# A change to a kernel

A Trainium2 kernel in raw Bass. Each change is traced through the code before it is run; then its result is given, and at the end why.

## The inputs

From the reference program:

~~~python
kernel_name = 'mk_prb_d1_jaxref_r8_197b30'
_drawn_inputs = setup_inputs
def setup_inputs(seed: int=0):
    np.random.seed(seed)
    _w = jnp.asarray
    def _L0_attn_setup():
        import jax, jax.numpy as jnp
        import numpy as np
        import math
        HIDDEN = 128
        HEADS = 16
        HEAD_DIM = HIDDEN // HEADS
        key = jax.random.key(seed)
        ks = jax.random.split(key, 7)
        B, S = (2, 256)
        scale = 1.0 / math.sqrt(HIDDEN)
        return {'x': jax.random.normal(ks[0], (B, S, HIDDEN), dtype=jnp.float32), 'Wq': jax.random.normal(ks[1], (HIDDEN, HIDDEN), dtype=jnp.float32) * scale, 'Wk': jax.random.normal(ks[2], (HIDDEN, HIDDEN), dtype=jnp.float32) * scale, 'Wv': jax.random.normal(ks[3], (HIDDEN, HIDDEN), dtype=jnp.float32) * scale, 'Wo': jax.random.normal(ks[4], (HIDDEN, HIDDEN), dtype=jnp.float32) * scale, 'quantum_phase': jax.random.normal(ks[5], (HEADS, HEAD_DIM), dtype=jnp.float32), 'quantum_amplitude': jnp.ones((HEADS, HEAD_DIM), dtype=jnp.float32)}
    _L0_attn_in = _L0_attn_setup()
    def _L0_ffn_setup():
        import jax, jax.numpy as jnp
        import numpy as np
        TOP_K = 2
        key = jax.random.key(seed)
        k1, k2, k3, k4 = jax.random.split(key, 4)
        B, S, H, F, E = (2, 256, 128, 352, 8)
        hidden_states = jax.random.normal(k1, (B, S, H), dtype=jnp.float32)
        wqkv = jax.random.normal(k2, (3 * E, H), dtype=jnp.float32) * 0.02
        w1 = jax.random.normal(k3, (E, 2 * F, H), dtype=jnp.float32) * 0.02
        w2 = jax.random.normal(k4, (E, H, F), dtype=jnp.float32) * 0.02
        return {'hidden_states': hidden_states, 'wqkv': wqkv, 'w1': w1, 'w2': w2}
    _L0_ffn_in = _L0_ffn_setup()
    _d = {'L0_attn_x': _L0_attn_in['x'], 'L0_attn_Wq': _L0_attn_in['Wq'], 'L0_attn_Wk': _L0_attn_in['Wk'], 'L0_attn_Wv': _L0_attn_in['Wv'], 'L0_attn_Wo': _L0_attn_in['Wo'], 'L0_attn_quantum_phase': _L0_attn_in['quantum_phase'], 'L0_attn_quantum_amplitude': _L0_attn_in['quantum_amplitude'], 'L0_ffn_wqkv': _L0_ffn_in['wqkv'], 'L0_ffn_w1': _L0_ffn_in['w1'], 'L0_ffn_w2': _L0_ffn_in['w2']}
    _x0 = _d['L0_attn_x']
    _d['L0_attn_x'] = jax.random.normal(jax.random.fold_in(jax.random.key(seed), 1), (1, 2048, 128), dtype=_x0.dtype)
    del _x0
    return _d
def setup_inputs(seed=0):
    import zlib
    import numpy as np
    out = dict(_drawn_inputs(seed))
    spreads = {'L0_attn_quantum_amplitude': (1.0, 0.6)}
    factors = {'L0_attn_Wq': 3.564,
     'L0_attn_Wk': 3.18,
     'L0_attn_quantum_phase': 3.175,
     'L0_ffn_wqkv': 8.0,
     'L0_ffn_w1': 8.0,
     'L0_ffn_w2': 8.0}
    for name, (base, spread) in spreads.items():
        noise = np.random.default_rng([zlib.crc32(name.encode()), seed]).standard_normal(out[name].shape)
        drawn = base * np.exp(spread * noise) if base else spread * noise
        out[name] = jnp.asarray(drawn.astype(out[name].dtype))
    for name, factor in factors.items():
        out[name] = (out[name] * factor).astype(out[name].dtype)
    return out
~~~

## The kernel

This version passes the check below. Parts that the changes do not touch are left out, as marked.

~~~python
from contextlib import ExitStack
import numpy as np
import concourse.bass as bass
from concourse import mybir
F32 = mybir.dt.float32
BF16 = mybir.dt.bfloat16
F16 = mybir.dt.float16
ALU = mybir.AluOpType
ACT = mybir.ActivationFunctionType
AX = mybir.AxisListType.X
P = 128
S = 2048
DM = 128
H = 16
D = 8
E = 8
F = 352
NT = S // P
CW = 512
NC = S // CW
FCH = [(0, 128), (128, 128), (256, 96)]
NF = len(FCH)
TILES = (2 * S + E * (P - 1)) // P
GROUP = 4
GROUPS = -(-TILES // GROUP)
ROW_PAIRS = -(-TILES // 2)
FP = NF * P
WITH_PLACE = DM + 4
ROWS = 2 * D
KQ = 1 + 3 * ROWS
HALF = S // 2
LARGE_GROUP, SMALL_GROUP = 3, 2
RING = LARGE_GROUP + SMALL_GROUP
PROBS = 3 * RING
PER_HEAD = NT * NC
SCORE_TILES = H * PER_HEAD
QUADS = PER_HEAD // NC
HALVES = 2
HW = CW // HALVES
SCORE_GROUPS = 2 * (SCORE_TILES // RING) + -(-(SCORE_TILES % RING) // LARGE_GROUP)
ROUNDS = -(-SCORE_TILES // RING)
SIDE_BANK = 5
FIRST_BANKS = (4, SIDE_BANK)
O_BANKS = (6, 7)
EXACT = 2
PLAIN = H - EXACT
JOBS = EXACT * NT * 2
FIRST_JOB_HEAD = 4
JOBS_A_HEAD = 8
JOB_QUAD = 4
PAIR_EXP_AT = 0
TOP_EXP_AT = 7
RANK_AT = 7
GATES_AT = 8
SECOND_AT = 23
EXPERTS_AT = 37
SCATTER_AT = 11
ROUNDS_A_TILE = 4
LATE_AT = 10
LATE = 2 * (16 - 12)
ROTATIONS = 12 + LATE
PARTS_AT = (15, 18)
SQUARES_AT = (20, 21)
STAGE_AT = 28
FIRST_NORMALISED = 7
HALF_HEADS = H // 2
EARLY = HALF_HEADS - EXACT
EXACT_AT = 156
ADD_AT = 12
ISQ8 = float(1.0 / np.sqrt(D))
TWO_PI = 2.0 * np.pi
PI_A = 6.28125
PI_B = float(np.float32(2.0 ** -20 * np.floor((TWO_PI - PI_A) * 2.0 ** 20)))
PI_C = float(TWO_PI - PI_A - PI_B)
ROUND = 12582912.0
PI_DOWN = 3.1415925
LOWEST = -3.0e38
EPS = 1e-5
PROJ_BANKS = (2, 3, 0, 1, 2, 3, 0, 1, 2, 3, 0, 1)
SUM_BANKS = (4, 6, 5, 0)
SPREAD = 4.3
ROOT_GUESS = float(0x5F3759DF)
ROOT_STEPS = 2
LEAST = float(np.exp(-62.0))
MOST = 1e33
ONES = 3
STAGES = 4
OPERAND = 64.0
SHIFT_STEP = 2048.0
TO_SHIFT = OPERAND * OPERAND / SHIFT_STEP
ABOVE = 30.0 / ISQ8 * TO_SHIFT
def build(nc, x, Wq, Wk, Wv, Wo, phase, amp, wqkv, w1, w2, ident_in, desc_in, cs_in, sel_in, tri_in, below_in, count_in, heads_in, earlier_in, of_head_in, places_in, out):
    scratch = nc.dram_tensor("qk_parts", [2, H, 2, ROWS, S], F16, kind="Internal").ap()
    shift_rows = nc.dram_tensor("shift_rows", [H, S], F16, kind="Internal").ap()
    kept_x = nc.dram_tensor("kept_x", [P, S], F32, kind="Internal").ap()
    whole = nc.dram_tensor("whole_qk", [2, H, ROWS, S], F32, kind="Internal").ap()
    slots_x = nc.dram_tensor("slots_x", [GROUPS * GROUP * P, WITH_PLACE], F32, kind="Internal").ap()
    results = nc.dram_tensor("results", [2 * S + TILES * P, DM], F32, kind="Internal").ap()
    tiles_x = slots_x.rearrange("(n p) d -> p n d", p=P)
    results_v = results[0:2 * S, :].rearrange("(t p r) d -> p t r d", p=P, r=2)
    x_v = x.rearrange("a (t p) d -> p (a t) d", p=P)
    out_v = out.rearrange("a (t p) d -> p (a t) d", p=P)
    with ExitStack() as ctx:
        def sb(name, shape, dt):
            return ctx.enter_context(nc.sbuf_tensor(name, shape, dt))
        def sem(name):
            return ctx.enter_context(nc.semaphore(name))
        acc = sb("acc", [P, NT, DM], F32)
        xnT = sb("xnT", [P, S + 1], F32)
        big = sb("big", [P, 4, S], F32)
        whole_rotated = [big[:, i, :] for i in range(4)]
        probs = big[:].rearrange("p a n -> p (a n)").rearrange("p (a n) -> p a n", n=CW)
        store = sb("store", [P, 10 * S], F16)
        parts = store[:, 0:8 * S].rearrange("p (a b n) -> p a b n", a=4, b=2)
        attn = xnT[:, 0:S].rearrange("p (t d) -> p t d", d=DM)
        parts_f32 = store[:].bitcast(F32)
        gathered = parts_f32[:, 3 * S:5 * S].rearrange("p (t r d) -> p t r d", r=2, d=DM)
        total = gathered[:, :, 0, :]
        staged = parts_f32[:, 0:STAGES * (2 * F + FP)].rearrange("p (a n) -> p a n", a=STAGES)
        w1_of = [staged[:, i, 0:2 * F] for i in range(STAGES)]
        w2_of = [staged[:, i, 2 * F:2 * F + FP].rearrange("p (f h) -> p f h", h=DM) for i in range(STAGES)]
        whole_x = parts_f32[:, 0:S]
        paired_x = parts_f32[:, 4 * S:5 * S]
        cs = sb("cs", [P, S], F32)
        hidT = cs[:, 0:2 * FP].rearrange("p (a f s) -> p a f s", a=2, f=NF)
        turned_gate = cs[:, 2 * FP:4 * FP].rearrange("p (a n) -> p a n", a=2)
        xg = cs[:, 4 * FP:4 * FP + 4 * DM].rearrange("p (a d) -> p a d", a=4)
        ident = sb("ident", [P, P], F32)
        desc = sb("desc", [P, E], F32)
        sel = sb("sel", [P, 8], F32)
        sel16 = sb("sel16", [P, 2, 8], BF16)
        square_sum = sb("square_sum", [P, 4], F32)
        square_kept = sb("square_kept", [P, 2], F32)
        ones = sb("ones", [P, P], F32)
        mean_square = sb("mean_square", [P, NT, H], F32)
        roots = sb("roots", [P, 4, NT, HALF_HEADS], F32)
        x_bits, root_bits = (roots[:, i, :, :].bitcast(mybir.dt.int32) for i in range(2))
        of_head = sb("of_head", [P, H], F32)
        squared_w = sb("squared_w", [P, 2, DM], F32)
        reach = sb("reach", [P, 3], F32)
        heads = sb("heads_h", [1, H], F32)
        earlier = sb("earlier_h", [1, H, H], F32)
        chosen = sb("chosen_h", [1, 2, HALF_HEADS], F32)
        rank = sb("rank", [1, 3, H], F32)
        rank_pairs = sb("rank_pairs", [1, 3, H, H], F32)
        head_order = sb("head_order", [1, H], mybir.dt.int32)
        weight_sums = sb("weight_sums", [P, H, NT], F32)
        in_range = sb("in_range", [P, 2, H * NT], F32)
        fine = sb("fine", [P, 1], F32)
        missing = sb("missing", [1, 1], F32)
        again = sb("again", [1, 1], mybir.dt.int32)
        other = sb("other", [P, H, NT], F32)
        wmat = sb("wmat", [P, 4, DM], F32)
        wo_mod = sb("wo_mod", [P, DM], F32)
        wqkv_sb = sb("wqkv_sb", [3 * E, DM], F32)
        wqkvT = sb("wqkvT", [P, 3 * E], F32)
        stats = sb("stats", [P, NT, 6], F32)
        mv = sb("mv", [P, NT, 2], F32)
        ve = sb("ve", [P, 4, NT], F32)
        rstd = sb("rstd", [P, NT], F32)
        ang = sb("ang", [P, 8, 3], F32)
        mod = sb("mod", [P, 3], F32)
        mod_up = sb("mod_up", [P, 2], F32)
        mix = sb("mix", [P, NT, 3 * E], F32)
        pair = sb("pair", [P, NT, E, E], F32)
        gate = sb("gate", [P, 8, NT, E], F32)
        top = sb("top", [P, 8, NT], F32)
        before_t = sb("before_t", [P, 2, 8 + NT, E], F32)
        warm = sb("warm", [P, 1], F32)
        tokens = sb("tokens", [P, E], F32)
        slot_of = gate[:, 3, :, :]
        tri = sb("tri", [P, P], F32)
        below = sb("below", [P, E, E], F32)
        count = sb("count", [1, TILES, E], F32)
        tiles_of = sb("tiles_of", [P, 6, E], F32)
        before = sb("before", [P, E, E], F32)
        ended = sb("ended", [1, TILES, E], F32)
        owner = sb("owner", [1, 2, TILES], F32)
        expert_of = sb("expert_of", [1, TILES], mybir.dt.int32)
        slot_f = sb("slot_f", [P, 2, NT], F32)
        places = sb("places_h", [P, NT + 2 * TILES], F32)
        carried = sb("carried", [P, TILES, 4], F32)
        choice = sb("choice", [P, 5, TILES], F32)
        weight_of = sb("weight_of", [P, TILES], F32)
        row_of = sb("row_of", [P, TILES], mybir.dt.uint32)
        slot = sb("slot", [P, 2, NT], mybir.dt.uint32)
        second = sb("second", [P, 2, S], F32)
        rotated = whole_rotated[0:2] + [second[:, i, :] for i in range(2)]
        squares = [big[:, 2 + i, 0:S // 2].bitcast(BF16) for i in range(2)]
        squares += [rotated[i][:, 0:S // 2].bitcast(BF16) for i in range(2, 4)]
        xgT = sb("xgT", [P, 2, P], F32)
        y = sb("y", [P, 4, DM], F32)
        vaug = sb("vaug", [P, H, NT, D + 1], F32)
        vh = sb("vh", [P, 2, NT, 32], F32)
        qa = [sb(f"qa{i}", [P, S], F16) for i in range(2)]
        ka = sb("ka", [P, 2 + EXACT, HALF], F16)
        m4 = sb("m4", [P, EXACT * NT, 2], F32)
        mx = sb("mx", [P, EXACT * NT], F32)
        shift = sb("shift", [P, 2, P], F16)
        exact_shift = sb("exact_shift", [EXACT * NT, P], F16)
        osb = sb("osb", [P, CW], F32)
        osbT = sb("osbT", [P, CW], F32)
        turned = osbT[:].rearrange("p (t d) -> p t d", d=32)
        rden = sb("rden", [P, NT, 1], F32)
        whole_q = second[0:1 + ROWS, 0, :]
        whole_k = second[0:1 + ROWS, 1, :]
        whole_mx = sb("whole_mx", [P, NT], F32)
        whole_shift = sb("whole_shift", [NT, P], F32)
        attnT = sb("attnT", [P, NT * WITH_PLACE], F32)
        xn_placed = attnT[:].rearrange("p (t d) -> p t d", d=WITH_PLACE)
        xn = xn_placed[:, :, 0:DM]
        qe = attnT[:, 0:S].bitcast(F16).rearrange("p (a n) -> p a n", a=EXACT)
        ps = ctx.enter_context(nc.psum_tensor("ps", [P, 8, CW], F32))
        x_in = [sem(f"x_in{i}") for i in range(4)]
        ident_ld, const_ld, wmat_ld, phase_ld, cs_ld = (sem(n) for n in ("ident_ld", "const_ld", "wmat_ld", "phase_ld", "cs_ld"))
        route_ld, head_ld = sem("route_ld"), sem("head_ld")
        dve_step, var_ready, sd_ready, xn_ready = (sem(n) for n in ("dve_step", "var_ready", "sd_ready", "xn_ready"))
        xt_ps, xt_ready, wrap_ready = (sem(n) for n in ("xt_ps", "xt_ready", "wrap_ready"))
        ang_ready, sin_ready, mod_ready = (sem(n) for n in ("ang_ready", "sin_ready", "mod_ready"))
        wqkv_ps, wqkv_ready, mix_ps = (sem(n) for n in ("wqkv_ps", "wqkv_ready", "mix_ps"))
        gexp_in, gexp_out = (sem(n) for n in ("gexp_in", "gexp_out"))
        chosen_ready, rank_ps, slot_ready, owner_ready, zeros_ready, rows_ready, zeros_wr, scattered = (
            sem(n) for n in ("chosen_ready", "rank_ps", "slot_ready", "owner_ready", "zeros_ready", "rows_ready", "zeros_wr", "scattered"))
        norm_parts, kmean_ready = sem("norm_parts"), sem("kmean_ready")
        proj_ps, rot_ready, v_ps, v_ready, ones_ready = (sem(n) for n in ("proj_ps", "rot_ready", "v_ps", "v_ready", "ones_ready"))
        x_kept, paired_ready = sem("x_kept"), sem("paired_ready")
        hi_ready, parts_ready, scratch_wr = (sem(n) for n in ("hi_ready", "parts_ready", "scratch_wr"))
        square_ps, square_ready, other_ready, order_ready = (
            sem(n) for n in ("square_ps", "square_ready", "other_ready", "order_ready"))
        squared_ready, norms_ps, reach_ready, reach_ps, reach_row = (
            sem(n) for n in ("squared_ready", "norms_ps", "reach_ready", "reach_ps", "reach_row"))
        other_ps, shift_ready, shift_wr = (sem(n) for n in ("other_ps", "shift_ready", "shift_wr"))
        sums_kept, fine_ready, fine_ps, again_ready = (sem(n) for n in ("sums_kept", "fine_ready", "fine_ps", "again_ready"))
        xg_ld = [sem(f"xg_ld{half}") for half in range(2)]
        y_wr = [sem(f"y_wr{i}") for i in range(4)]
        placed, carried_ld, rows_of_ready, results_ld = (sem(n) for n in ("placed", "carried_ld", "rows_of_ready", "results_ld"))
        xgT_ready, a_ready, g_ready, gate_ready, a_taken = (
            sem(n) for n in ("xgT_ready", "a_ready", "g_ready", "gate_ready", "a_taken"))
        hidT_ready, y_ready, y_copied, y_added = (
            sem(n) for n in ("hidT_ready", "y_ready", "y_copied", "y_added"))
        staged_ld = [sem(f"staged_ld{i}") for i in range(STAGES)]
        aug_ld = [sem(f"aug_ld{i}") for i in range(2)]
        exact_ld, exact_shift_ld = sem("exact_ld"), sem("exact_shift_ld")
        score_ready, exp_done, pv_done, vh_ready = (sem(n) for n in ("score_ready", "exp_done", "pv_done", "vh_ready"))
        m_ready, m_reduced, mx_ready, mxT_ready, exact_shift_ready = (
            sem(n) for n in ("m_ready", "m_reduced", "mx_ready", "mxT_ready", "exact_shift_ready"))
        o_copied, o_turned, rden_ready, attn_ready = (sem(n) for n in ("o_copied", "o_turned", "rden_ready", "attn_ready"))
        whole_ld, whole_wr, whole_cs, whole_x_ld = (sem(n) for n in ("whole_ld", "whole_wr", "whole_cs", "whole_x_ld"))
        w_proj, w_rot, w_rows, w_max, w_taken, w_mx, w_mxT, w_shift, w_shift_ld = (
            sem(n) for n in ("w_proj", "w_rot", "w_rows", "w_max", "w_taken", "w_mx", "w_mxT", "w_shift", "w_shift_ld"))
        w_score, w_exp, w_pv, w_out, w_turned, w_rden, w_head = (
            sem(n) for n in ("w_score", "w_exp", "w_pv", "w_out", "w_turned", "w_rden", "w_head"))
        at_ps, at_ready, fin_ps, fin_ready, out_wr, wo_ready = (
            sem(n) for n in ("at_ps", "at_ready", "fin_ps", "fin_ready", "out_wr", "wo_ready"))
        block = ctx.enter_context(nc.Block())
        def after(eng, signal, value):
            if not (isinstance(value, int) and value <= 0):
                eng.wait_ge(signal, value)
        def first_of(g):
            return min(RING * (g // 2) + LARGE_GROUP * (g % 2), SCORE_TILES)
        def group_tiles(g):
            return range(first_of(g), first_of(g + 1))
        def bank_of(n):
            return n % RING
        def prob_of(n):
            return n % PROBS
        def tile_at(n):
            p, r = n // PER_HEAD, n % PER_HEAD
            s = r % 8
            return p, r // 8, s if s < NC else s - NC ^ 1, r % 2
        def tiles_of_quad(q):
            return range(NC * q, NC * q + NC)
        def groups_for(n):
            whole, rest = divmod(n, RING)
            return 2 * whole + -(-rest // LARGE_GROUP)
        def quads_for(n):
            return (n - 1) // NC + 1
        def job_in(half, k):
            r, i = k // NT, k % NT
            return r, i, half
        def near_keys(ap, i):
            first = (i - 2 + i % 2) // 2 % 4
            blocks = ap.rearrange("p (a n) -> p a n", n=2 * P)
            return blocks[:, 0::3, :] if first == 3 else blocks[:, first:first + 2, :]
        def jobs_before(p):
            return min(max(p - FIRST_JOB_HEAD, 0) * JOBS_A_HEAD, JOBS)
        def expert_step(r):
            m, step = divmod(r - EXPERTS_AT, ROUNDS_A_TILE)
            return (m, step) if 0 <= m <= TILES and step < 3 else (None, None)
        def result_round(m):
            return EXPERTS_AT + ROUNDS_A_TILE * (m + 1)
# ... lines 292 to 309 left out
        def quads_in(pieces):
            return [u // HALVES for u in pieces if u % HALVES == HALVES - 1]
        def groups_of_round(r):
            return range(2 * r, min(2 * r + 2, SCORE_GROUPS))
        def load_operands(eng, h, q, k, half, loaded):
            def one(ap):
                return ap.rearrange("o a r n -> (o a r) n")
# ... lines 317 to 322 left out
        def run_again(eng):
            eng.wait_ge(again_ready, 1)
            return eng.If(eng.value_load(again[0:1, 0:1], min_val=0, max_val=H * S) != 0)
# ... lines 326 to 344 left out
            def store_part(i, part):
                if part == 0:
                    sp.wait_ge(hi_ready, i + 1)
                else:
                    sp.wait_ge(parts_ready, i + 1)
                g, which = i // 2, i % 2
                sp.dma_start(scratch[which, 8 * g:8 * g + 8, part, :, :].rearrange("h r n -> r h n"),
                             parts[:, i, part, :]).then_inc(scratch_wr, 16)
            def load_shift(p, h, half):
                sp.dma_start(qa[p % 2][64 * half:64 * half + 1, :], shift_rows[bass.ds(h, 1), :]).then_inc(aug_ld[p % 2], 16)
# ... lines 355 to 373 left out
            def load_results():
                for i in range(4):
                    sp.wait_ge(y_wr[i], -(-(TILES - i) // 4) * 16)
                for q in range(4):
                    sp.dma_start(gathered[:, 4 * q:4 * q + 4, :, :], results_v[:, 4 * q:4 * q + 4, :, :]).then_inc(results_ld, 16)
            def load_exact_shifts():
                sp.wait_ge(exact_shift_ready, 1)
                for r in range(EXACT):
                    for half in range(2):
                        sp.dma_start(qe[64 * half:64 * half + 1, r, :].rearrange("o (t p) -> o t p", p=P),
                                     exact_shift[NT * r:NT * r + NT, :]).then_inc(exact_shift_ld, 16)
# ... lines 385 to 395 left out
            def store_shifts(g):
                sp.wait_ge(shift_ready, g + 1)
                sp.dma_start(shift_rows[HALF_HEADS * g:HALF_HEADS * g + HALF_HEADS, :].rearrange("h (t p) -> (h t) p", p=P),
                             shift[:, g, :]).then_inc(shift_wr, 16)
# ... lines 400 to 475 left out
        def _(pool):
# ... lines 477 to 479 left out
            nc.gpsimd.memset(before_t[:], 0.0).then_inc(ones_ready, 1)
            nc.gpsimd.memset(ones[:], 1.0).then_inc(ones_ready, 1)
            pool.wait_ge(wmat_ld, 4 * 16)
            nc.gpsimd.tensor_tensor(squared_w[:], wmat[:, 0:2, :], wmat[:, 0:2, :], ALU.mult).then_inc(squared_ready, 1)
# ... lines 484 to 490 left out
            def head_values(p):
                if p == EARLY:
                    pool.wait_ge(order_ready, 2)
                h = pool.value_load(head_order[0:1, p:p + 1], min_val=0, max_val=H - 1)
                nc.gpsimd.tensor_copy(vh[:, p % 2, :, 0:D + 1], vaug[:, bass.ds(h, 1), :, :].rearrange("p o t d -> p (o t) d")).then_inc(vh_ready, 1)
            def scatter_result(m):
                if m == 0:
                    pool.wait_ge(rows_of_ready, 1)
                pool.wait_ge(y_copied, m + 1)
                nc.gpsimd.indirect_dma_start(results, bass.IndirectOffsetOnAxis(ap=row_of[:, m:m + 1], axis=0),
                                             y[:, m % 4, :], None).then_inc(y_wr[m % 4], 16)
# ... lines 502 to 510 left out
            def scatter_rows(j):
                r, t = j // NT, j % NT
                nc.gpsimd.indirect_dma_start(slots_x, bass.IndirectOffsetOnAxis(ap=slot[:, r, t:t + 1], axis=0),
                                             xn_placed[:, t, :], None).then_inc(scattered, 16)
# ... lines 515 to 545 left out
            def values(q):
                act.wait_ge(v_ps, q + 1)
                nc.scalar.copy(vaug[:, :, 4 * q:4 * q + 4, 0:D],
                               ps[:, 6 + q % 2, :].rearrange("p (t h d) -> p h t d", t=4, h=H)).then_inc(v_ready, 1)
            def high_part(i):
                act.wait_ge(rot_ready, 4 * (i + 1))
                nc.scalar.copy(parts[:, i, 0, :], rotated[i]).then_inc(hi_ready, 1)
            def square(i):
                act.wait_ge(hi_ready, i + 1)
                nc.scalar.activation(squares[i], parts[:, i, 0, :], ACT.Square, scale=1.0 / OPERAND,
                                     accum_out=square_sum[:, i:i + 1]).then_inc(norm_parts, 1)
            def other_of_first():
                act.wait_ge(square_ready, 1)
                nc.scalar.activation(other[:, 0:HALF_HEADS, :].rearrange("p h t -> p t h"), mean_square[:, :, 0:HALF_HEADS], ACT.Sqrt,
                                     scale=SPREAD * SPREAD).then_inc(other_ready, 1)
# ... lines 561 to 576 left out
            def gate_of(m):
                act.wait_ge(a_ready, m + 1)
                after(act, hidT_ready, m - 1)
                nc.scalar.activation(turned_gate[:, m % 2, :], ps[:, SIDE_BANK, 0:FP], ACT.Tanh, scale=0.5).then_inc(gate_ready, 1)
            def weights(g):
                tiles = group_tiles(g)
                act.wait_ge(score_ready, g + 1)
                if tiles[-1] >= PROBS:
                    act.wait_ge(pv_done, quads_for(tiles[-1] - PROBS + 1) * HALVES)
                nc.scalar.activation(probs[:, prob_of(tiles[0]):prob_of(tiles[-1]) + 1, :],
                                     ps[:, bank_of(tiles[0]):bank_of(tiles[-1]) + 1, :],
                                     ACT.Exp, scale=ISQ8 / (OPERAND * OPERAND)).then_inc(exp_done, 1)
            def project(r):
                for q in range(4):
                    act.wait_ge(at_ps, 4 * r + q + 1)
                    nc.scalar.copy(attnT[:, 0:S].rearrange("p (c b j) -> p b c j", c=NC, j=32)[:, 4 * q:4 * q + 4, :, :],
                                   ps[:, q, :].rearrange("p (b c j) -> p b c j", b=4, c=NC)).then_inc(at_ready, 1)
# ... lines 594 to 613 left out
        def _(dve):
            chain = [0]
            def then(ins):
                chain[0] += 1
                ins.then_inc(dve_step, 1)
                dve.wait_ge(dve_step, chain[0])
# ... lines 620 to 652 left out
            def rest(i):
                if i >= 2:
                    nc.vector.tensor_copy(parts[:, i, 0, :], rotated[i]).then_inc(hi_ready, 1)
                dve.wait_ge(hi_ready, i + 1)
                nc.vector.tensor_tensor(parts[:, i, 1, :], rotated[i], parts[:, i, 0, :], ALU.subtract).then_inc(parts_ready, 1)
            def rotate(n):
                i, c = n // NC, n % NC
                dve.wait_ge(proj_ps, n + 1)
                nc.vector.scalar_tensor_tensor(rotated[i][:, CW * c:CW * c + CW], ps[:, PROJ_BANKS[n], :], mod_up[:, i // 2:i // 2 + 1],
                                               cs[:, CW * c:CW * c + CW], ALU.mult, ALU.mult).then_inc(rot_ready, 1)
            def rotate_late(j):
                n, side = 12 + j // 2, j % 2
                i, first = n // NC, CW * (n % NC) + HW * side
                dve.wait_ge(proj_ps, 12 + j + 1)
                nc.vector.scalar_tensor_tensor(rotated[i][:, first:first + HW], ps[:, SIDE_BANK, HW * side:HW * side + HW], mod_up[:, i // 2:i // 2 + 1],
                                               cs[:, first:first + HW], ALU.mult, ALU.mult).then_inc(rot_ready, 1)
            def square_late(i):
                dve.wait_ge(parts_ready, i + 1)
                then(nc.vector.scalar_tensor_tensor(squares[i], parts[:, i, 0, :], 1.0 / (OPERAND * OPERAND), parts[:, i, 0, :], ALU.mult, ALU.mult,
                                                    accum_out=square_sum[:, i:i + 1]))
                nc.vector.tensor_copy(square_kept[:, i - 2:i - 1], square_sum[:, i:i + 1]).then_inc(norm_parts, 1)
# ... lines 674 to 685 left out
            def key_weights(g):
                dve.wait_ge(const_ld, 3 * 16)
                dve.wait_ge(norm_parts, 2 * g + 2)
                nc.vector.tensor_scalar(sel16[:, g, :], sel[:], (square_sum[:, 1:2], square_kept[:, 1:2])[g], 1.0 / S,
                                        ALU.mult, ALU.mult).then_inc(kmean_ready, 1)
            def mean_squares(g):
                heads_of = slice(HALF_HEADS * g, HALF_HEADS * g + HALF_HEADS)
                dve.wait_ge(square_ps, g + 1)
                nc.vector.tensor_copy(mean_square[:, :, heads_of],
                                      ps[:, FIRST_BANKS[g], 0:NT * HALF_HEADS].rearrange("p (t h) -> p t h", t=NT)).then_inc(square_ready, 1)
            def shifts(g):
                dve.wait_ge(other_ps, g + 1)
                nc.vector.tensor_scalar(shift[:, g, :], ps[:, SIDE_BANK, P:2 * P], -TO_SHIFT, None, ALU.mult).then_inc(shift_ready, 1)
# ... lines 699 to 706 left out
            def take_reach():
                dve.wait_ge(reach_ps, 1)
                then(nc.vector.tensor_copy(rank[:, 0, :], ps[0:1, SIDE_BANK, 2:2 + H]))
# ... lines 710 to 726 left out
            def order_first():
                then(nc.vector.tensor_scalar(chosen[:, 0, :], rank[:, 1, 0:HALF_HEADS], EARLY - 0.5, None, ALU.is_lt))
                then(nc.vector.tensor_scalar(chosen[:, 1, :], rank[:, 1, 0:HALF_HEADS], EARLY - 0.5, None, ALU.is_ge))
                order_heads(0, EARLY, HALF_HEADS)
            def order_rest():
                first_half = rank[:, 0, 0:HALF_HEADS]
                then(nc.vector.tensor_tensor(first_half, first_half, chosen[:, 1, :], ALU.mult))
                then(nc.vector.scalar_tensor_tensor(first_half, chosen[:, 0, :], -1.0, first_half, ALU.mult, ALU.add))
                place(H)
                order_heads(EARLY, H, H)
# ... lines 737 to 752 left out
            def over_j(ap):
                return ap.unsqueeze(3).to_broadcast([P, NT, E, E])
            def over_e(ap):
                return ap.unsqueeze(2).to_broadcast([P, NT, E, E])
            def by_token(ap):
                return ap.unsqueeze(2).to_broadcast([P, NT, E])
# ... lines 759 to 806 left out
            def rows_out(m):
                dve.wait_ge(xg_ld[m // 2 % 2], (m // 4 + 1) * 4 * 16)
                after(dve, g_ready, m - 1)
                nc.vector.transpose(xgT[:, m % 2, :], xg[:, m % 4, :]).then_inc(xgT_ready, 1)
            def take_a(m):
                k = m % 2
                dve.wait_ge(gate_ready, m + 1)
                dve.wait_ge(a_ready, m + 1)
                nc.vector.scalar_tensor_tensor(turned_gate[:, k, :], turned_gate[:, k, :], 1.0, ps[:, SIDE_BANK, 0:FP],
                                               ALU.add, ALU.mult).then_inc(a_taken, 1)
            def take_g(m):
                k = m % 2
                dve.wait_ge(g_ready, m + 1)
                dve.wait_ge(a_taken, m + 1)
                after(dve, y_ready, m - 1)
                nc.vector.scalar_tensor_tensor(hidT[:, k, :, :].rearrange("p f s -> p (f s)"), turned_gate[:, k, :], 0.5,
                                               ps[:, SIDE_BANK, 0:FP], ALU.mult, ALU.mult).then_inc(hidT_ready, 1)
            def result_out(m):
                dve.wait_ge(y_ready, m + 1)
                after(dve, y_wr[m % 4], m // 4 * 16)
                nc.vector.tensor_scalar(y[:, m % 4, :], ps[:, SIDE_BANK, FP:FP + DM], weight_of[:, m:m + 1], None,
                                        ALU.mult).then_inc(y_copied, 1)
            def gates():
                dve.wait_ge(gexp_out, 2)
                then(nc.vector.tensor_scalar(top[:, 6, :], top[:, 5, :], 1.0, None, ALU.add))
                then(nc.vector.reciprocal(top[:, 6, :], top[:, 6, :]))
                then(nc.vector.tensor_tensor(top[:, 7, :], top[:, 5, :], top[:, 6, :], ALU.mult))
            def place_tokens():
                gates()
                for k, value in enumerate((top[:, 6, :], top[:, 7, :], slot_f[:, 0, :], places[:, 0:NT])):
                    nc.vector.tensor_copy(xn_placed[:, :, DM + k], value).then_inc(placed, 1)
# ... lines 838 to 859 left out
            def copy_out(p):
                dve.wait_ge(pv_done, QUADS * (p + 1) * HALVES)
                after(dve, o_turned, p)
                nc.vector.tensor_copy(osb[:], ps[:, O_BANKS[p % 2], :]).then_inc(o_copied, 1)
            def normalise(p):
                dve.wait_ge(order_ready, 1 if p < EARLY else 2)
                h = dve.value_load(head_order[0:1, p:p + 1], min_val=0, max_val=H - 1)
                dve.wait_ge(o_copied, p + 1)
                after(dve, attn_ready, p)
                after(dve, sums_kept, p)
# ... lines 870 to 875 left out
            def take_max(p, j, r, i, c):
                dve.wait_ge(m_ready, j + 1)
                nc.vector.tensor_reduce(m4[:, NT * r + i, c:c + 1], ps[:, O_BANKS[(p - 1) % 2], :], AX, ALU.max).then_inc(m_reduced, 1)
            def make_exact_shift(p):
                dve.wait_ge(m_reduced, JOBS)
                nc.vector.tensor_reduce(mx[:], m4[:], AX, ALU.max).then_inc(mx_ready, 1)
                dve.wait_ge(mxT_ready, 1)
                nc.vector.tensor_scalar(exact_shift[:], ps[0:EXACT * NT, O_BANKS[(p - 1) % 2], 0:P], -1.0 / SHIFT_STEP, -ABOVE,
                                        ALU.mult, ALU.add).then_inc(exact_shift_ready, 1)
            for r, jobs, pieces in rounds():
# ... lines 886 to 930 left out
                if r == EXPERTS_AT + 3:
                    rows_of_results()
            copy_out(H - 1)
            normalise(H - 1)
            dve.wait_ge(sums_kept, H)
            all_sums = weight_sums[:].rearrange("p h t -> p (h t)")
            then(nc.vector.tensor_scalar(in_range[:, 0, :], all_sums, LEAST, None, ALU.is_ge))
            then(nc.vector.scalar_tensor_tensor(in_range[:, 1, :], all_sums, MOST, in_range[:, 0, :], ALU.is_le, ALU.mult))
            nc.vector.tensor_reduce(fine[:], in_range[:, 1, :], AX, ALU.add).then_inc(fine_ready, 1)
            def add_attention(r, q):
                dve.wait_ge(fin_ps, 4 * r + q + 1)
                nc.vector.tensor_tensor(total[:, 4 * q:4 * q + 4, :], acc[:, 4 * q:4 * q + 4, :],
                                        ps[:, SUM_BANKS[q], :].rearrange("p (t d) -> p t d", t=4), ALU.add).then_inc(fin_ready, 1)
            dve.wait_ge(y_added, 8)
            dve.wait_ge(fine_ps, 1)
            then(nc.vector.tensor_scalar(missing[:], ps[0:1, 7, 0:1], -1.0, float(H * S), ALU.mult, ALU.add))
            nc.vector.tensor_copy(again[:], missing[:]).then_inc(again_ready, 1)
            for q in range(4):
                add_attention(0, q)
            def attend_whole():
                dve.wait_ge(whole_cs, 16)
                for n in range(16):
                    i, c = n // NC, n % NC
                    dve.wait_ge(w_proj, n + 1)
                    nc.vector.scalar_tensor_tensor(whole_rotated[i][:, CW * c:CW * c + CW], ps[:, n % 2, :], mod[:, i // 2:i // 2 + 1],
                                                   cs[:, CW * c:CW * c + CW], ALU.mult, ALU.mult).then_inc(w_rot, 1)
                dve.wait_ge(w_rot, 16)
                nc.vector.memset(whole_k[0:1, :], 1.0).then_inc(w_rows, 1)
                nc.vector.memset(rden[:], 0.0).then_inc(w_head, 1)
                with dve.Fori(0, H) as h:
                    dve.wait_ge(w_head, h + 1)
                    nc.vector.memset(whole_q[0:1, :], 0.0).then_inc(w_rows, 1)
                    nc.vector.tensor_copy(vh[:, 0, :, 0:D + 1], vaug[:, bass.ds(h, 1), :, :].rearrange("p o t d -> p (o t) d")).then_inc(w_rows, 1)
                    for i in range(NT):
                        dve.wait_ge(w_max, h * NT + (i + 1))
                        nc.vector.tensor_reduce(whole_mx[:, i:i + 1], ps[:, 0:NC, :].rearrange("p c n -> p (c n)"), AX, ALU.max).then_inc(w_taken, 1)
                    dve.wait_ge(w_mxT, h + 1)
                    nc.vector.tensor_scalar(whole_shift[:], ps[0:NT, 5, 0:P], -1.0, None, ALU.mult).then_inc(w_shift, 1)
                    dve.wait_ge(w_pv, h * NT + NT)
                    nc.vector.tensor_copy(osb[:], ps[:, 4, :]).then_inc(w_out, 1)
                    dve.wait_ge(w_out, h + 1)
                    nc.vector.transpose(osbT[:], osb[:]).then_inc(w_turned, 1)
                    dve.wait_ge(w_turned, h + 1)
                    nc.vector.reciprocal(rden[:], turned[:, :, D:D + 1]).then_inc(w_rden, 1)
                    dve.wait_ge(w_rden, h + 1)
                    nc.vector.tensor_tensor(attn[:, :, bass.ds(h * D, D)], turned[:, :, 0:D], rden[:].to_broadcast([P, NT, D]), ALU.mult).then_inc(w_head, 1)
            with run_again(dve):
                attend_whole()
                for q in range(4):
                    add_attention(1, q)
        @block.tensor
        def _(pe):
            pe.wait_ge(ident_ld, 16)
            pe.wait_ge(const_ld, 3 * 16)
            nc.tensor.transpose(ps[:, 2, 0:3 * E], wqkv_sb[:], ident[0:3 * E, 0:3 * E]).then_inc(wqkv_ps, 1)
            def turn_x(c):
                if c >= 2:
                    pe.wait_ge(xt_ready, c - 1)
                for k in range(4):
                    pe.wait_ge(xn_ready, 4 * c + k + 1)
                    ins = nc.tensor.transpose(ps[:, c % 2, P * k:P * k + P], xn[:, 4 * c + k, :], ident[:])
                ins.then_inc(xt_ps, 1)
            def rotate(n):
                i, c = n // NC, n % NC
                g, which = i // 2, i % 2
                if n < 4:
                    pe.wait_ge(xt_ready, max(c + 1, n + 1))
                else:
                    pe.wait_ge(rot_ready, n - 3)
                for half in range(2):
                    ins = nc.tensor.matmul(ps[64 * half:64 * half + 64, PROJ_BANKS[n], :], wmat[:, which, 64 * g:64 * g + 64],
                                           xnT[:, CW * c:CW * c + CW], start=True, stop=True, tile_position=(0, 64 * half))
                ins.then_inc(proj_ps, 1)
            def rotate_late(j):
                n, side = 12 + j // 2, j % 2
                i, first = n // NC, CW * (n % NC) + HW * side
                pe.wait_ge(rot_ready, 12 + j)
                pe.wait_ge(slot_ready, 1)
                for half in range(2):
                    ins = nc.tensor.matmul(ps[64 * half:64 * half + 64, SIDE_BANK, HW * side:HW * side + HW],
                                           wmat[:, i % 2, 64 * (i // 2):64 * (i // 2) + 64], xnT[:, first:first + HW],
                                           start=True, stop=True, tile_position=(0, 64 * half))
                ins.then_inc(proj_ps, 1)
            def values(t):
                if t % 4 == 0:
                    pe.wait_ge(paired_ready, t // 4 + 1)
                if t % 4 == 0 and t >= 8:
                    pe.wait_ge(v_ready, t // 4 - 1)
                ins = nc.tensor.matmul(ps[:, 6 + t // 4 % 2, DM * (t % 4):DM * (t % 4) + DM],
                                       paired_x[:, P * t:P * t + P], wmat[:, 2, :], start=True, stop=True)
                if t % 4 == 3:
                    ins.then_inc(v_ps, 1)
            def square_sums(g):
                pe.wait_ge(norm_parts, 2 * g + 2)
                pe.wait_ge(kmean_ready, g + 1)
                for t in range(NT):
                    at = t * HALF_HEADS
                    ins = nc.tensor.matmul(ps[:, FIRST_BANKS[g], at:at + HALF_HEADS], squares[2 * g][:, P * t:P * t + P], sel16[:, g, :],
                                           start=True, stop=True)
                ins.then_inc(square_ps, 1)
            def turn_other(g):
                pe.wait_ge(other_ready, g + 1)
                nc.tensor.transpose(ps[:, SIDE_BANK, P:2 * P],
                                    other[:, HALF_HEADS * g:HALF_HEADS * g + HALF_HEADS, :].rearrange("p h t -> p (h t)"),
                                    ident[:]).then_inc(other_ps, 1)
            def column_norms():
                pe.wait_ge(squared_ready, 1)
                pe.wait_ge(ones_ready, ONES)
                for which in range(2):
                    ins = nc.tensor.matmul(ps[:, SIDE_BANK, which:which + 1], squared_w[:, which, :], ones[:, 0:1], start=True, stop=True)
                ins.then_inc(norms_ps, 1)
            def sum_by_head():
                pe.wait_ge(reach_ready, 1)
                pe.wait_ge(head_ld, 3 * 16)
                nc.tensor.matmul(ps[0:1, SIDE_BANK, 2:2 + H], reach[:, 2:3], of_head[:], start=True, stop=True).then_inc(reach_ps, 1)
            def mix_tokens(t):
                ins = nc.tensor.matmul(ps[:, 5, 3 * E * t:3 * E * t + 3 * E], xnT[:, P * t:P * t + P], wqkvT[:], start=True, stop=True)
                if t == NT - 1:
                    ins.then_inc(mix_ps, 1)
            def rank_tokens():
                pe.wait_ge(chosen_ready, 1)
                pe.wait_ge(route_ld, 4 * 16)
                pe.wait_ge(ones_ready, ONES)
                nc.tensor.matmul(ps[:, 5, FP:FP + E], tri[:], tokens[:], start=True, stop=True)
                nc.tensor.matmul(ps[:, 5, FP + E:FP + 2 * E], ones[:], tokens[:], start=True, stop=True).then_inc(rank_ps, 1)
            pe.wait_ge(wmat_ld, 4 * 16)
            turn_x(0)
            turn_x(1)
            pe.wait_ge(wqkv_ready, 1)
            rotate(0)
            turn_x(2)
            rotate(1)
            column_norms()
            turn_x(3)
            rotate(2)
            rotate(3)
            sum_by_head()
            for n in range(4, 8):
                rotate(n)
            for t in range(8):
                values(t)
            rotate(8)
            rotate(9)
            rotate(10)
            square_sums(0)
            for t in range(8, 12):
                values(t)
            turn_other(0)
            rotate(11)
            for t in range(12, NT):
                values(t)
            pe.wait_ge(shift_ready, 1)
            for t in range(NT):
                mix_tokens(t)
            def widen(m, b, ready):
                if m == 0:
                    pe.wait_ge(order_ready, 2)
                    pe.wait_ge(slot_ready, 1)
                pe.wait_ge(staged_ld[m % STAGES], (m // STAGES + 1) * 32)
                pe.wait_ge(xgT_ready, m + 1)
                after(pe, hidT_ready, m)
                after(pe, y_copied, m)
                if b == 1:
                    pe.wait_ge(a_taken, m + 1)
                for f, (f0, n) in enumerate(FCH):
                    for c in range(0, n, 32):
                        ins = nc.tensor.matmul(ps[c:c + 32, SIDE_BANK, P * f:P * f + P],
                                               w1_of[m % STAGES][:, F * b + f0 + c:F * b + f0 + c + 32],
                                               xgT[:, m % 2, :], start=True, stop=True, tile_position=(0, c))
                ins.then_inc(ready, 1)
            def result(m):
                pe.wait_ge(hidT_ready, m + 1)
                after(pe, y_copied, m)
                for f, (f0, n) in enumerate(FCH):
                    for c in range(0, P, 32):
                        ins = nc.tensor.matmul(ps[c:c + 32, SIDE_BANK, FP:FP + DM], hidT[0:n, m % 2, f, c:c + 32],
                                               w2_of[m % STAGES][0:n, f, :], start=f == 0, stop=f == NF - 1, tile_position=(0, c))
                ins.then_inc(y_ready, 1)
            def expert_work(r):
                m, step = expert_step(r)
                if step == 0:
                    if m > 0:
                        result(m - 1)
                elif step == 1 and m < TILES:
                    widen(m, 0, a_ready)
                elif step == 2 and m < TILES:
                    widen(m, 1, g_ready)
            def project(r, q):
                if r == 0:
                    pe.wait_ge(attn_ready, H)
                else:
                    pe.wait_ge(w_head, H + 1)
                for k in range(4):
                    ins = nc.tensor.transpose(ps[:, q, P * k:P * k + P], attn[:, 4 * q + k, :], ident[:])
                ins.then_inc(at_ps, 1)
            def project_out(r, q):
                for k in range(4):
                    t = 4 * q + k
                    ins = nc.tensor.matmul(ps[:, SUM_BANKS[q], DM * k:DM * k + DM], attnT[:, P * t:P * t + P], wo_mod[:], start=True, stop=True)
                ins.then_inc(fin_ps, 1)
            def project_all(r):
                for q in range(4):
                    project(r, q)
                if r == 0:
                    pe.wait_ge(fine_ready, 1)
                    nc.tensor.matmul(ps[0:1, 7, 0:1], ones[:, 0:1], fine[:], start=True, stop=True).then_inc(fine_ps, 1)
                pe.wait_ge(at_ready, 4 * r + 4)
                for q in range(4):
                    project_out(r, q)
            def operands(p):
                if p < PLAIN:
                    return qa[p % 2][:], ka[:, p % 2, :]
                return qe[:, p - PLAIN, :], ka[:, 2 + p - PLAIN, :]
            def scores(g):
                after(pe, exp_done, g - 1)
                for n in group_tiles(g):
                    p, o, c, b = tile_at(n)
                    if n % PER_HEAD == 0 and p < PLAIN:
                        pe.wait_ge(aug_ld[p % 2], (p // 2 + 1) * 10 * 16)
                    elif n % PER_HEAD == 0:
                        pe.wait_ge(exact_shift_ld, EXACT * 2 * 16)
                    q, k = operands(p)
                    at = 64 * b
                    ins = nc.tensor.matmul(ps[:, bank_of(n), :], k[at:at + KQ, P * o:P * o + P], q[at:at + KQ, CW * c:CW * c + CW],
                                           start=True, stop=True, tile_position=(at, 0))
                ins.then_inc(score_ready, 1)
            def weighted_values(u):
                w, half = u // HALVES, u % HALVES
                p, k = w // QUADS, w % QUADS
                tiles = tiles_of_quad(w)
                cols = slice(HW * half, HW * half + HW)
                if half == 0:
                    pe.wait_ge(exp_done, groups_for(tiles[-1] + 1))
                if k == 0 and half == 0:
                    pe.wait_ge(vh_ready, p + 1)
                    after(pe, o_copied, p - 1)
                    after(pe, m_reduced, jobs_before(p))
                    if jobs_before(p) == JOBS:
                        pe.wait_ge(exact_shift_ready, 1)
                if k == 0 and half == 0:
                    return
                if k == 0:
                    cols = slice(0, CW)
                for n in tiles:
                    _, o, c, b = tile_at(n)
                    ins = nc.tensor.matmul(ps[32 * c:32 * c + 32, O_BANKS[p % 2], cols], vh[:, p % 2, o + 8 * b, :],
                                           probs[:, prob_of(n), cols], start=k == 0, stop=u == QUADS * HALVES * (p + 1) - 1, tile_position=(0, 32 * c))
                ins.then_inc(pv_done, HALVES if k == 0 else 1)
            def max_job(p, j, r, i, c):
                if j == 0:
                    pe.wait_ge(exact_ld, EXACT * 8 * 16)
                pe.wait_ge(o_copied, p)
                after(pe, m_reduced, j)
                at = 64 * c
                nc.tensor.matmul(ps[:, O_BANKS[(p - 1) % 2], :], qe[at:at + KQ, r, P * i:P * i + P],
                                 near_keys(ka[at:at + KQ, 2 + r, :], i), start=True, stop=True,
                                 tile_position=(at, 0)).then_inc(m_ready, 1)
            def turn_maxima(p):
                pe.wait_ge(mx_ready, 1)
                nc.tensor.transpose(ps[0:EXACT * NT, O_BANKS[(p - 1) % 2], 0:P], mx[:], ident[:]).then_inc(mxT_ready, 1)
            def between(w):
                p, k = w // QUADS, w % QUADS
                if jobs_before(p) < JOBS and jobs_before(p + 1) == JOBS and k == QUADS - 2:
                    turn_maxima(p)
            pe.wait_ge(wo_ready, 1)
            pe.wait_ge(rot_ready, 12)
            pe.wait_ge(v_ready, 4)
            for r, jobs, pieces in rounds():
                for job in jobs[:-1]:
                    max_job(*job)
                for g in groups_of_round(r):
                    scores(g)
                    if g == 2 * r:
                        for job in jobs[-1:]:
                            max_job(*job)
                if r == RANK_AT:
                    rank_tokens()
                if LATE_AT <= r < LATE_AT + LATE:
                    rotate_late(r - LATE_AT)
                if r == SECOND_AT:
                    pe.wait_ge(slot_ready, 1)
                    square_sums(1)
                if r == SECOND_AT + 2:
                    turn_other(1)
                for u in pieces:
                    weighted_values(u)
                    if u % HALVES == HALVES - 1:
                        between(u // HALVES)
                expert_work(r)
            project_all(0)
            def attend_whole():
                pe.wait_ge(whole_x_ld, 16)
                for n in range(16):
                    i, c = n // NC, n % NC
                    g, which = i // 2, i % 2
                    after(pe, w_rot, n - 1)
                    for half in range(2):
                        ins = nc.tensor.matmul(ps[64 * half:64 * half + 64, n % 2, :], wmat[:, which, 64 * g:64 * g + 64],
                                               whole_x[:, CW * c:CW * c + CW], start=True, stop=True, tile_position=(0, 64 * half))
                    ins.then_inc(w_proj, 1)
                with pe.Fori(0, H) as h:
                    pe.wait_ge(whole_ld, h * 32 + 32)
                    pe.wait_ge(w_rows, h * 2 + 3)
                    for i in range(NT):
                        if i > 0:
                            pe.wait_ge(w_taken, h * NT + i)
                        for c in range(NC):
                            ins = nc.tensor.matmul(ps[:, c, :], whole_q[:, P * i:P * i + P], whole_k[:, CW * c:CW * c + CW], start=True, stop=True)
                        ins.then_inc(w_max, 1)
                    pe.wait_ge(w_taken, h * NT + NT)
                    nc.tensor.transpose(ps[0:NT, 5, 0:P], whole_mx[:], ident[:]).then_inc(w_mxT, 1)
                    pe.wait_ge(w_shift_ld, h * 16 + 16)
                    for t in range(NT):
                        for c in range(NC):
                            ins = nc.tensor.matmul(ps[:, c, :], whole_k[:, P * t:P * t + P], whole_q[:, CW * c:CW * c + CW], start=True, stop=True)
                        ins.then_inc(w_score, 1)
                        pe.wait_ge(w_exp, h * NT + (t + 1))
                        for c in range(NC):
                            ins = nc.tensor.matmul(ps[32 * c:32 * c + 32, 4, :], vh[:, 0, t, :], probs[:, c, :],
                                                   start=t == 0, stop=t == NT - 1, tile_position=(0, 32 * c))
                        ins.then_inc(w_pv, 1)
                    pe.wait_ge(w_head, h + 2)
            with run_again(pe):
                pe.wait_ge(fin_ready, 4)
                attend_whole()
                project_all(1)
_INS = ["L0_attn_x", "L0_attn_Wq", "L0_attn_Wk", "L0_attn_Wv", "L0_attn_Wo", "L0_attn_quantum_phase",
        "L0_attn_quantum_amplitude", "L0_ffn_wqkv", "L0_ffn_w1", "L0_ffn_w2"]
def kernel(**inputs):
    import concourse.bacc as _bacc
    from concourse.bass_utils import run_bass_kernel_spmd as _run
    angle = 2.0 * np.pi * np.arange(S, dtype=np.float64) / S
    rows = np.stack([np.cos(angle), np.sin(angle)]).astype(np.float32)
    shape_constants = {
        "identity": np.eye(P, dtype=np.float32),
        "descending": np.tile(np.arange(E, 0, -1, dtype=np.float32), (P, 1)),
        "cos_sin": np.repeat(rows, P // 2, axis=0),
        "head_of_row": np.tile(np.eye(8, dtype=np.float32), (2 * D, 1)),
        "earlier": np.triu(np.ones((P, P), np.float32), 1),
        "lower_expert": np.tile(np.tril(np.ones((E, E), np.float32), -1), (P, 1, 1)),
        "tile_number": np.repeat(np.arange(TILES, dtype=np.float32), E).reshape(1, TILES, E),
        "head_number": np.arange(H, dtype=np.float32).reshape(1, H),
        "earlier_head": np.tril(np.ones((H, H), np.float32), -1).reshape(1, H, H),
        "head_of_column": np.kron(np.eye(2, dtype=np.float32), np.tile(np.eye(8, dtype=np.float32), (D, 1))),
        "places": np.concatenate([2 * np.arange(1, S + 1).reshape(NT, P).T, np.arange(TILES * P).reshape(TILES, P).T,
                                  2 * S + np.arange(TILES * P).reshape(TILES, P).T], axis=1).astype(np.float32),
    }
    nc = _bacc.Bacc("TRN2", target_bir_lowering=False, num_devices=1)
    arrays, args = {}, []
    for name in _INS:
        arrays[f"in_{name}"] = np.ascontiguousarray(inputs[name])
    w2_rows = np.zeros((E, DM, FP), np.float32)
    w2_rows[:, :, 0:F] = arrays["in_L0_ffn_w2"]
    arrays["in_L0_ffn_w1"] = np.ascontiguousarray(arrays["in_L0_ffn_w1"].transpose(0, 2, 1))
    arrays["in_L0_ffn_w2"] = np.ascontiguousarray(w2_rows.reshape(E, DM, NF, P).transpose(0, 3, 2, 1))
    for name in ("in_L0_attn_Wq", "in_L0_attn_Wk"):
        arrays[name] = np.ascontiguousarray(arrays[name].reshape(DM, 2, 8, D).transpose(0, 1, 3, 2).reshape(DM, DM))
    for name in ("in_L0_attn_quantum_phase", "in_L0_attn_quantum_amplitude"):
        by_half = [np.tile(arrays[name][8 * g:8 * g + 8, :].T.reshape(P // 2), 2) for g in range(2)]
        arrays[name] = np.ascontiguousarray(np.stack(by_half + [arrays[name].reshape(P)], axis=1))
    arrays.update(shape_constants)
    for name, a in arrays.items():
        args.append(nc.dram_tensor(name, a.shape, mybir.dt.from_np(a.dtype), kind="ExternalInput").ap())
    out = nc.dram_tensor("out", (1, S, DM), F32, kind="ExternalOutput").ap()
    build(nc, *args, out)
    result = _run(nc, [arrays], core_ids=[0])
    return result.results[0]["out"]
~~~

## The check

Each version is built for the chip and then run in the instruction-level simulator with its race detector on. The run must end, and the outputs must be finite and agree with the reference within bounds. A version can fail by a data race, a semaphore race, a deadlock, NaN or inf, wrong values, a read of memory that it has not written, or a refusal by the build. The simulator fills memory that was never written with NaN and refuses most reads of bytes that still belong to an earlier tile. The race detector takes semaphore waits and drains, with what follows from them, as order. Queue order serves between TensorE's matmuls and transposes, except in the row-tile case below; on another engine it does not order a compute instruction's write after an earlier compute instruction's read, whatever the distance. It also counts as data races, when nothing orders them, two engines on one PSUM bank and 32-partition quadrant, reads included; two matmuls from different row tiles of one tiling mode into one bank and quadrant; and two Pool instructions in which different Q7 cores both read or both write the same 16 partitions, the cores being counted from each operand's start partition. A wait on an engine's compute instruction covers its earlier compute instructions. Most reads of SBUF or PSUM bytes last written under another tensor's name are refused, padding included.

## Change 1, to the kernel above

~~~diff
--- before.py
+++ after.py
@@ -59,6 +59,7 @@
 LATE_AT = 10
 LATE = 2 * (16 - 12)
 ROTATIONS = 12 + LATE
+LAST_TURNS = 10
 PARTS_AT = (15, 18)
 SQUARES_AT = (20, 21)
 STAGE_AT = 28
@@ -1128,7 +1129,13 @@
                     t = 4 * q + k
                     ins = nc.tensor.matmul(ps[:, SUM_BANKS[q], DM * k:DM * k + DM], attnT[:, P * t:P * t + P], wo_mod[:], start=True, stop=True)
                 ins.then_inc(fin_ps, 1)
+            def keep_on(n):
+                for _ in range(n):
+                    nc.tensor.matmul(ps[:, O_BANKS[H % 2], 0:P], ones[:], ones[:], start=True, stop=True)
             def project_all(r):
+                if r == 0:
+                    pe.wait_ge(o_copied, H - 1)
+                    keep_on(LAST_TURNS)
                 for q in range(4):
                     project(r, q)
                 if r == 0:
~~~

### Trace

1. Hunks in diff order.
 - Hunk 1 adds the Python constant `LAST_TURNS = 10`. It touches no buffer or semaphore.
 - Hunk 2 adds `keep_on(n)`: n matmuls with both operands `ones[:]` into `ps[:, O_BANKS[H % 2], 0:P]`. `project_all(0)` now first waits `o_copied` at H - 1 and calls `keep_on(10)`. It touches PSUM bank O_BANKS[0] = 6, columns 0 to 127, reads `ones`, and increments nothing.

2. The constant. `LAST_TURNS` has one use, and no printed name collides with it. In `keep_on`, the loop variable `_` is local. `keep_on` is defined before `project_all(0)` is called. Closed.

3. Operand legality. `ones` is `[P, P]` F32 in SBUF. lhsT is 128 x 128 and rhs is 128 x 128, so the output is 128 partitions by 128 fp32, or 512 bytes within one 2 KiB bank. The PSUM page of the Trainium skill allows an output of up to one bank. Both operands have the same dtype, and they start at partition 0. Legal.

4. Who writes `ones`? Pool runs `nc.gpsimd.memset(ones[:], 1.0).then_inc(ones_ready, 1)`. TensorE has already executed `pe.wait_ge(ones_ready, ONES)` in `column_norms` and again in `rank_tokens`. Could one of the three increments be missing when 3 is seen? The value 3 with ONES = 3 needs all of them, provided the unprinted third is the only other one; `rank_tokens` reads all of `ones[:]` on the same basis. No printed line rewrites `ones`, and the later `fine_ps` matmul still reads it. A read by TensorE leaves it unchanged.

5. Can the wait hang? Only `copy_out` increments `o_copied`: p = 0 gives 1, p = 7 gives 8, p = 14 gives 15, p = 15 gives 16. `copy_out(14)` needs `pv_done` at QUADS * 15 * HALVES. QUADS = 64 / 4 = 16, so the target is 16 * 15 * 2 = 480. Head 14's pieces increment by 2 for k = 0 (half 1) and by 1 for the other 30, giving 32 a head and 480 after head 14. All of those are issued in the rounds, before `project_all(0)`. The lines of `rounds` and part of the Vector loop are left out. However, `copy_out(H - 1)` is printed after the loop with no wait upon anything in `project_all`, and its `after(dve, o_turned, p)` concerns earlier turns. The next TensorE wait, `pe.wait_ge(attn_ready, H)`, already requires all 16 heads normalised, each after `dve.wait_ge(o_copied, p + 1)`. The new wait is weaker than that one, so no new cycle arises.

6. Is the wait a semaphore race? One engine makes every increment, one per head, in queue order. There is no clear. The value 15 can only be the copy of head 14.

7. Does bank 6 still hold live data? Head 14 accumulates in O_BANKS[0] = 6; head 15 in O_BANKS[1] = 7. The last read of bank 6 is `nc.vector.tensor_copy(osb[:], ps[:, O_BANKS[14 % 2], :])`, whose completion is the fifteenth increment. If the new wait were 14, this would race; with H - 1 = 15 it does not. `copy_out(15)`, which may still be running, reads bank 7. Different banks, so no conflict.

8. Other users of bank 6. Values evacuation by ScalarE ended before `pe.wait_ge(v_ready, 4)`. Max jobs end at p = 12, since (12 - 4) * 8 = 64 = JOBS. `turn_maxima` at p = 11 uses O_BANKS[10 % 2] = 6, and its Vector read ends before `exact_shift_ready`, waited at p = 12. The trailing expert results use bank 5 and the scores use banks 0 to 4. ScalarE's last exp reads none of bank 6. Closed.

9. Row tiles. `keep_on` uses the full array. Earlier row-tiled max jobs wrote bank 6, but their reads and head 14's copy are behind the wait. Among the ten matmuls and later `project_out(0, 1)`, all are full-array TensorE writes, where queue order serves.

10. Accumulation bits. Each new matmul has `start=True`, which clears the whole bank's bits. Is a group open there? Head 14 has finished, and head 15's group lies in bank 7. `project_out(0, 1)` later writes all four 128-column blocks of SUM_BANKS[1] = 6, each with `start=True`, overwriting the value 128 left by the ones product. `add_attention` reads bank 6 only after `fin_ps` at 2. The skipped-in rerun, r == 1, adds nothing.

11. Weighing. The riskiest access is the write to bank 6 against the Vector copy of head 14. It is closed by `pe.wait_ge(o_copied, H - 1)`. The junk values are overwritten before any read. No fault is found; the forecast is a pass.

Verdict before the run: it passes the check (chance of passing: 96 in 100).

### Result

The version passed the check. It also gave the right result on a Trainium2 chip.

## Why change 1 passed

A near version failed with a data race:

~~~text
PsumBankConflict: PSUM bank conflict (core 0): PE WRITE(ps) and the earlier DVE READ(ps) both use PSUM bank 6, partitions 0-31, and nothing orders them: the earlier instruction is DVE instruction #493 and engine PE is only synchronized with DVE instructions through #491.
Prior Instruction I-5135 : DVE TensorCopy wait:S[o_turned]>=14 out=[dt.float32@osb_set:[[512, 128], [1, 512]]] in=[dt.float32@ps_set+3072:[[4096, 128], [1, 512]]]  update:S[o_copied]++1
[cut]
~~~

From that version to this one:

~~~diff
--- before.py
+++ after.py
@@ -1135,4 +1135,5 @@
             def project_all(r):
                 if r == 0:
+                    pe.wait_ge(o_copied, H - 1)
                     keep_on(LAST_TURNS)
                 for q in range(4):
~~~

`keep_on` writes `ps[:, O_BANKS[H % 2], 0:P]`. H % 2 is 0, so the bank is 6, where even heads accumulate. Head 14 is the last of them, and the Vector engine empties it in `copy_out(14)`. TensorE's own last printed wait on these copies is `after(pe, o_copied, p - 1)` at head 15. Its value is 14, which covers only heads 0 to 13. The wait that covers all heads, `pe.wait_ge(attn_ready, H)`, stands in `project`, after `keep_on`. The added `pe.wait_ge(o_copied, H - 1)` asks for 15, the increment of `copy_out(14)`, so bank 6 is free. Head 15's copy reads bank 7 and may still run.

The near version differs only by lacking that line. Its message names a PE write and DVE instruction #493, a TensorCopy from `ps_set+3072`. 3072 / 512 is bank 6, and the copy's wait `S[o_turned]>=14` marks p = 14. The message says PE was synchronized only through #491. Sharing of one bank and 32-partition quadrant by two engines without order is a conflict by the message, and the PSUM page asks for a semaphore guard by bank × quadrant.

The products are dead values: `project_out(0, 1)` overwrites all of bank 6 with `start=True` before `add_attention(0, 1)` reads it.

The trace in hindsight. The forecast was right. Step 7 decided it: it matched bank 6 to head 14 and the wait of 15 to that head's copy. Recounted: 32 increments a head and 480 after head 14; 64 max jobs by p = 12; 128 from the ones product; `fin_ps` at 2 before bank 6 is read. Step 4 rested on an unprinted third `ones_ready` increment, and step 5 on the partly unseen `rounds` and Vector loop. The pass settles both doubts for the simulator: no hang and no read of unwritten `ones`. The chip run also gave the right result. Step 7 spoke of a race with a wait of 14 (not run); the near version shows the race with no wait there at all.

To carry over. When filler matmuls are put into a PSUM bank that another engine empties, find the last copy out of that bank and check that TensorE is ordered after it before the first filler, for example by a wait for that copy's own increment or for one of a later compute instruction of that engine, which covers it; a wait that stands after the fillers or one for an earlier head's count does not serve. Check too that the bank is wholly overwritten before its next read.
